# A change to a kernel

A Trainium2 kernel in raw Bass. Each change is traced through the code before it is run; then its result is given, and at the end why.

## The inputs

From the reference program:

~~~python
kernel_name = 'mk_prb_d1_jaxref_r8_603534'
_drawn_inputs = setup_inputs
def setup_inputs(seed: int=0):
    np.random.seed(seed)
    _w = jnp.asarray
    def _L0_attn_setup():
        import jax, jax.numpy as jnp
        import numpy as np
        N_HEAD = 16
        MIN_CTX = 32
        FULL_CTX = 128
        def _pruning_ratio(T):
            if T < MIN_CTX:
                return 1.0
            if T >= FULL_CTX:
                return 0.2
            progress = (T - MIN_CTX) / (FULL_CTX - MIN_CTX)
            return 0.5 - 0.3 * progress
        key = jax.random.key(seed)
        ks = jax.random.split(key, 3)
        B, T, C = (2, 256, 128)
        x = jax.random.normal(ks[0], (B, T, C), jnp.float32)
        w_attn = jax.random.normal(ks[1], (3 * C, C), jnp.float32) * 0.02
        b_attn = jnp.zeros((3 * C,), jnp.float32)
        w_proj = jax.random.normal(ks[2], (C, C), jnp.float32) * 0.02
        b_proj = jnp.zeros((C,), jnp.float32)
        return {'x': x, 'w_attn': w_attn, 'b_attn': b_attn, 'w_proj': w_proj, 'b_proj': b_proj}
    _L0_attn_in = _L0_attn_setup()
    def _L0_ffn_setup():
        import jax, jax.numpy as jnp
        import numpy as np
        B, S, D_MODEL, D_FF, E, R, TOP_K = (4, 256, 128, 512, 8, 16, 2)
        key = jax.random.key(seed)
        ks = jax.random.split(key, 9)
        sd = 1.0 / np.sqrt(D_MODEL)
        return {'hidden_states': jax.random.normal(ks[0], (B, S, D_MODEL), jnp.float32), 'wi': jax.random.normal(ks[1], (D_FF, D_MODEL), jnp.float32) * sd, 'bi': jax.random.normal(ks[2], (D_FF,), jnp.float32) * 0.01, 'wo': jax.random.normal(ks[3], (D_MODEL, D_FF), jnp.float32) * (1.0 / np.sqrt(D_FF)), 'bo': jax.random.normal(ks[4], (D_MODEL,), jnp.float32) * 0.01, 'lora_A': jax.random.normal(ks[5], (E, R, D_MODEL), jnp.float32) * sd, 'lora_B': jax.random.normal(ks[6], (E, D_FF, R), jnp.float32) * 0.02, 'gate_w': jax.random.normal(ks[7], (E, D_MODEL), jnp.float32) * sd, 'gate_b': jax.random.normal(ks[8], (E,), jnp.float32) * 0.01}
    _L0_ffn_in = _L0_ffn_setup()
    _d = {'L0_attn_x': _L0_attn_in['x'], 'L0_attn_w_attn': _L0_attn_in['w_attn'], 'L0_attn_b_attn': _L0_attn_in['b_attn'], 'L0_attn_w_proj': _L0_attn_in['w_proj'], 'L0_attn_b_proj': _L0_attn_in['b_proj'], 'L0_ffn_wi': _L0_ffn_in['wi'], 'L0_ffn_bi': _L0_ffn_in['bi'], 'L0_ffn_wo': _L0_ffn_in['wo'], 'L0_ffn_bo': _L0_ffn_in['bo'], 'L0_ffn_lora_A': _L0_ffn_in['lora_A'], 'L0_ffn_lora_B': _L0_ffn_in['lora_B'], 'L0_ffn_gate_w': _L0_ffn_in['gate_w'], 'L0_ffn_gate_b': _L0_ffn_in['gate_b']}
    _x0 = _d['L0_attn_x']
    _d['L0_attn_x'] = jax.random.normal(jax.random.fold_in(jax.random.key(seed), 1), (8, 512, 128), dtype=_x0.dtype)
    del _x0
    return _d
def setup_inputs(seed=0):
    import zlib
    import numpy as np
    out = dict(_drawn_inputs(seed))
    spreads = {'L0_attn_b_attn': (0.0, 0.531), 'L0_attn_b_proj': (0.0, 0.1)}
    factors = {'L0_attn_w_attn': 8.0,
     'L0_attn_w_proj': 3.586,
     'L0_ffn_bi': 8.0,
     'L0_ffn_bo': 6.371,
     'L0_ffn_gate_b': 23.412}
    for name, (base, spread) in spreads.items():
        noise = np.random.default_rng([zlib.crc32(name.encode()), seed]).standard_normal(out[name].shape)
        drawn = base * np.exp(spread * noise) if base else spread * noise
        out[name] = jnp.asarray(drawn.astype(out[name].dtype))
    for name, factor in factors.items():
        out[name] = (out[name] * factor).astype(out[name].dtype)
    return out
~~~

## The kernel

This version passes the check below. Parts that the changes do not touch are left out, as marked.

~~~python
from contextlib import ExitStack
import concourse.bass as bass
from concourse import mybir
F32 = mybir.dt.float32
BF16 = mybir.dt.bfloat16
ALU = mybir.AluOpType
ACT = mybir.ActivationFunctionType
AX = mybir.AxisListType.X
P = 128
B, T, C = 8, 512, 128
STEPS = 4
NH, HD = 16, 8
NA = T // P
FF, NE, R = 512, 8, 16
NF = FF // P
KEEP = max(1, int(T * 0.2)) - 1
SCALE = 1.0 / HD ** 0.5
EPS = 1e-5
BIG = 1.0e30
MARK = -3.0e38
FAST = 2
SLACK = 8 * FAST
HALVINGS = 8
REACH = 1.25
AIM = KEEP - SLACK / 2 + 0.5
PADS = SLACK
ROUNDS = -(-KEEP // 8)
WIDE = PADS + T
VW = HD + 1
Q_PART = (0, 0, 1, 1, 0, 2)
K_PART = (0, 1, 0, 1, 2, 0)
STACK = 8 * len(Q_PART)
ROWS = 96
UNITS = [(a, h, 4 // w) for a, w in ((0, 1), (1, 2), (2, 4), (3, 4)) for h in range(0, NH, 4 // w)]
NU = len(UNITS)
LAST = [max(u for u in range(NU) if UNITS[u][0] == a) for a in range(NA)]
HEADS_TO = [sum(x[2] for x in UNITS[:u + 1]) for u in range(NU)]
OFF = [P * a * (a + 1) // 2 for a in range(NA + 1)]
FOFF = [sum(T - P * x for x in range(c)) for c in range(NA + 1)]
NS_RING, NT_RING, NM_RING = 3, 2, 2
NA_RING, NP_RING = 6, 4
LAG_T, LAG_P = 3, 6
TAIL = 12
HIDDEN_AT = (14, 18, 22, 26)
FFN_JOBS = [("z", 1, "act"), ("mask0", 2, "dve"), ("mask1", 3, "dve")] + \
    [(f"h{f}{j}", HIDDEN_AT[f] + j, "act") for f in range(NF) for j in range(2)] + \
    [("down", 31, "dve")]
ATT_JOBS = [(f"yt{a}", LAST[a] + LAG_P + 2, "act") for a in range(NA)] + \
    [("proj0", 39, "dve"), ("proj1", LAST[3] + LAG_P + 4, "dve")]
EARLY_JOBS = [("xt", 2, "act"), ("q", 3, "act"), ("k", 4, "act"), ("gate", 8, "dve")]
LATE_JOBS = [(f"s{c}", c, "dve") for c in range(NA)] + [("v", 4, "dve")] + \
    [(f"f{a}", 5 + a, "dve") for a in range(NA)] + [("flag", 31, "dve")]
AHEAD = 10
SEARCH_AT = 9
MARK_AT = SEARCH_AT + 2 * HALVINGS
def early_at(n):
    return NU * n - AHEAD if n else 0
def late_at(n):
    return NU * n + 5 if n else 11
SETUP_JOBS = ["w_attn", "w_in", "w_out", "lora_b", "small", "rows"]
class Plan:
    def __init__(self, steps, preps, setup):
        jobs = [(-1, (name, 0), "act") for name in SETUP_JOBS] if setup else []
        for k in range(steps):
            jobs += [(NU * k + o, (name, k), who) for name, o, who in FFN_JOBS + ATT_JOBS]
        for n in range(preps):
            jobs += [(early_at(n) + o, (name, n), who) for name, o, who in EARLY_JOBS]
            jobs += [(late_at(n) + o, (name, n), who) for name, o, who in LATE_JOBS]
        jobs.sort(key=lambda x: x[0])
        self.at, self.number, self.place, self.reads, self.last = {}, {}, {}, {}, []
        counts = {"act": 0, "dve": 0}
        for i, (t, key, who) in enumerate(jobs):
            self.at.setdefault(t, []).append(key)
            self.number[key] = i
            if key[0][0] == "h" and key[0][2] == "1":
                self.place[key] = self.place[key[0][:2] + "0", key[1]]
# ... lines 77 to 82 left out
def build(nc, x, w_attn, b_attn, w_proj, b_proj, wi, bi, wo, bo, lora_a, lora_b, gate_w, gate_b, out):
    ctx = ExitStack()
    with ctx:
        def sb(name, shape, dt=F32):
            return ctx.enter_context(nc.sbuf_tensor(name, shape, dt))
        def sem(name):
            return ctx.enter_context(nc.semaphore(name))
        ident = sb("ident", [P, P])
        ident16 = sb("ident16", [P, P], BF16)
        ones = sb("ones", [P, T])
        later = sb("later", [P, 2, T])
        causal = sb("causal", [P, P])
        minus_half = sb("minus_half", [P, NA])
        rank = sb("rank", [P, NA, NE])
        ar = sb("ar", [P, NA_RING, T])
        raw = ar[:, :, :].rearrange("p n t -> p (n t)")
        raw_attn = raw[:, 0:384].rearrange("p (t c) -> p t c", t=3)
        raw_wi = raw[:, 384:896].rearrange("p (f c) -> p f c", f=NF)
        raw_wo = raw[:, 896:1408]
        raw_b = raw[:, 1408:1920].rearrange("p (f e r) -> p f e r", f=NF, e=NE)
        raw_a = raw[:, 1920:2048]
        raw_wp = raw[:, 2048:2176]
        raw_gate = sb("raw_gate", [NE, C])
        raw_bi = sb("raw_bi", [NF, P])
        raw_bqk = sb("raw_bqk", [2, P])
        bqk_dh = sb("bqk_dh", [2, P])
        bias_row = sb("bias_row", [1, P + NE])
        bp_row = sb("bp_row", [1, C])
        bo_row = sb("bo_row", [1, C])
        bo2_row = sb("bo2_row", [1, C])
        wq = sb("wq", [C, P])
        wk = sb("wk", [C, P])
        wv = sb("wv", [C, P])
        wi_t = sb("wi_t", [C, FF])
        wo_t = sb("wo_t", [P, NF, C])
        b_t = sb("b_t", [NE * R, FF])
        a_t = sb("a_t", [C, NE * R])
        wp_t = sb("wp_t", [P, C])
        gate_t = sb("gate_t", [C, NE])
        bi_col = sb("bi_col", [P, NF])
        bqk_col = sb("bqk_col", [P, 2])
        bias_b = sb("bias_b", [P, P + NE])
        xs = sb("xs", [P, 2, NA, C])
        stats = sb("stats", [P, NA, 6])
        mv = sb("mv", [P, NA, 2])
        var = sb("var", [P, NA])
        rstd = sb("rstd", [P, NA])
        xn = sb("xn", [P, NA, C])
        xnt = sb("xnt", [C, 2, T])
        qk32 = sb("qk32", [P, 2, T])
        parts = sb("parts", [P, 2, 3, T], BF16)
        qs = sb("qs", [ROWS, 2, NH, T], BF16)
        ks = sb("ks", [ROWS, 2, NH, T], BF16)
        va = sb("va", [P, 2, NA, NH * VW])
        s0 = sb("s0", [P, FOFF[NA]])
        ft = sb("ft", [P, FOFF[NA]])
        nf = sb("nf", [P, OFF[NA]])
        work = sb("work", [P, NA, WIDE])
        junk = sb("junk", [P, 2, T], BF16)
        greatest = sb("greatest", [P, NA])
        halves = sb("halves", [P, HALVINGS, NA])
        cut = sb("cut", [P, NA])
        above = sb("above", [P, NA])
        step_to = sb("step_to", [P, NA])
        count = sb("count", [P, NA])
        bad = sb("bad", [P, 2, NA])
        flag = sb("flag", [1, 1])
        flag_i = sb("flag_i", [1, 1], mybir.dt.int32)
        pads01 = sb("pads01", [P, NA, PADS])
        query = sb("query", [P, NA])
        reach = sb("reach", [P, NA])
        all_low = sb("all_low", [P, NA])
        few = sb("few", [P, NA])
        pad_no = sb("pad_no", [P, NA, PADS])
        top8 = sb("top8", [P, NA, 8])
        mask = sb("mask", [P, 2, OFF[NA]])
        logit = sb("logit", [P, NA, NE])
        less = sb("less", [P, NA, NE + 1])
        expd = sb("expd", [P, NA, NE + 1])
        eq = sb("eq", [P, NA, NE])
        tie = sb("tie", [P, NA, NE])
        hot = sb("hot", [P, 2, NA, NE])
        best = sb("best", [P, 4, NA])
        den = sb("den", [P, NA])
        vsum = sb("vsum", [P, 2, NA])
        rest = sb("rest", [P, 2, T])
        hot_x = sb("hot_x", [P, 2, 2, NA, NE * R], BF16)
        z = sb("z", [P, T])
        zm = sb("zm", [P, 2, T])
        h = sb("h", [P, 4, T])
        hsum = sb("hsum", [P, NF, T])
        down = sb("down", [P, NA, C])
        mx = sb("mx", [P, NA_RING, 4])
        pr = sb("pr", [P, NP_RING, T])
        rec = sb("rec", [P, NH])
        y = sb("y", [P, NA, NH, HD])
        yt = sb("yt", [P, NA, P])
        res = sb("res", [P, NA, C])
        def bank(name):
            return ctx.enter_context(nc.psum_tensor(name, [P, 512], F32))
        ps_s = [bank(f"ps_s{i}") for i in range(NS_RING)]
        ps_t = [bank(f"ps_t{i}") for i in range(NT_RING)]
        ps_o = bank("ps_o")
        ps_m = [bank(f"ps_m{i}") for i in range(NM_RING)]
        names = ["w_in", "x_in", "const", "w_prep", "scored", "masked", "shifted", "turned", "weighed",
# ... lines 188 to 205 left out
        def run_block(i, steps, preps, setup=False):
            plan = Plan(steps, preps, setup)
            into = (lambda n: 0) if setup else (lambda n: (n + 1) % 2)
            end = NU * max(steps, preps) + TAIL
            def early(t):
                return [(n, t - early_at(n)) for n in range(preps) if t >= early_at(n)]
            def late(t):
                return [(n, t - late_at(n)) for n in range(preps) if t >= late_at(n)]
            def full(name, k):
                return plan.number[name, k] + 1
            def wait_full(eng, name, k):
                eng.wait_ge(m_full, full(name, k))
            def wait_read(eng, name, k):
                who, n = plan.reads[name, k]
                eng.wait_ge(act_read if who == "act" else dve_read, n)
            def m_bank(name, k):
                return ps_m[plan.place[name, k] % NM_RING]
            with nc.Block() as block:
                def store(sp, k, part):
                    wait_read(sp, ("proj0", "proj1")[part], k)
                    lo, hi = ((0, NA - 1), (NA - 1, NA))[part]
                    b = i * STEPS + k
                    sp.dma_start(out_d[bass.ds(b, 1), :, lo:hi, :].rearrange("o p a c -> p (o a) c"),
                                 res[:, lo:hi, :]).then_inc(stored, 16)
                @block.sync
                def _(sp):
# ... lines 232 to 249 left out
                    def fetch(n):
                        if n >= 1:
                            wait_read(sp, "down", n - 1)
                        b = i * STEPS + (1 + n)
                        if n == STEPS - 1:
                            b = (B - STEPS) - i * (B - STEPS)
                        sp.dma_start(xs[:, into(n), :, :],
                                     x_d[bass.ds(b, 1)].rearrange("o p a c -> p (o a) c")).then_inc(x_in, 16)
                    if not setup:
                        fetch(0)
                    for k in range(max(steps, preps)):
                        if k < preps:
                            for t in range(2):
# ... lines 263 to 268 left out
                                for j in range(len(part)):
                                    sp.dma_start(stack[8 * j:8 * j + 8, into(k), :, :], parts[:, t, part[j], :])\
                                        .then_inc(stacked, 16)
                        if k >= 1 and steps:
# ... lines 273 to 282 left out
                def _(pool):
                    chain = [0]
                    def link(ins):
                        chain[0] += 1
                        ins.then_inc(pool_chain, 1)
                        pool.wait_ge(pool_chain, chain[0])
                    if setup:
# ... lines 290 to 307 left out
                        link(nc.gpsimd.iota(pad_no[:, :, :], pattern=[[0, NA], [1, PADS]], base=0, channel_multiplier=0,
                                            allow_small_or_imprecise_dtypes=True))
                        nc.gpsimd.memset(va[:, :, :, :], 1.0).then_inc(const, 1)
                    def pool_early(n, e):
                        if e == 0:
# ... lines 313 to 326 left out
                    def pool_late(n, e):
# ... lines 328 to 332 left out
                        if MARK_AT + 7 <= e < MARK_AT + 7 + NA:
# ... lines 334 to 338 left out
                            if not setup:
                                pool.wait_ge(masked, NH * NA * n)
                            nc.gpsimd.tensor_tensor(mask[:, into(n), OFF[a]:OFF[a + 1]], nf[:, OFF[a]:OFF[a + 1]],
                                                    work[:, a, PADS:PADS + P * (a + 1)], ALU.add)\
                                .then_inc(mask_done, 1)
                    for t in range(end):
                        k, o = divmod(t, NU)
                        if k < steps:
                            a, h0, g = UNITS[o]
                            w = P * (a + 1)
                            for j in range(g):
                                col = ar[:, t % NA_RING, w * j:w * j + w]
                                pool.wait_ge(masked, NH * NA * k + HEADS_TO[o] - g + j + 1)
                                nc.gpsimd.tensor_scalar(col, col, -1.0, mx[:, t % NA_RING, j:j + 1], ALU.mult, ALU.add)\
                                    .then_inc(shifted, 1)
# ... lines 354 to 366 left out
                def _(act):
                    chain = [0]
                    def link(ins):
                        chain[0] += 1
                        ins.then_inc(act_chain, 1)
                    def copy(dst, src, name, k, last=True, **kw):
                        ins = nc.scalar.activation(dst, src, ACT.Identity, **kw)
                        ins.then_inc(act_read if last else act_chain, 1)
                    if setup:
                        wait_full(act, "w_attn", 0)
                        m = m_bank("w_attn", 0)
                        copy(wq[:, :].rearrange("c (d h) -> c d h", d=HD), m[:, 0:128].rearrange("c (h d) -> c d h", d=HD),
                             "w_attn", 0, False)
                        copy(wk[:, :].rearrange("c (d h) -> c d h", d=HD),
                             m[:, 128:256].rearrange("c (h d) -> c d h", d=HD), "w_attn", 0, False)
                        copy(wv[:, :], m[:, 256:384], "w_attn", 0)
                        wait_full(act, "w_in", 0)
# ... lines 384 to 398 left out
                    def act_early(n, e):
                        if e == 9:
# ... lines 401 to 404 left out
                            for j in range(2):
                                nc.scalar.activation(
                                    hot_x[:, into(n), j].rearrange("p a (e r) -> p (a e) r", r=R),
                                    hot[:, j].rearrange("p a (e o) -> p (a e) o", o=1).to_broadcast([P, NA * NE, R]),
                                    ACT.Identity).then_inc(hot_wide, 1)
# ... lines 410 to 413 left out
                    def act_late(n, e):
                        if SEARCH_AT <= e < MARK_AT and (e - SEARCH_AT) % 2 == 0:
                            r = (e - SEARCH_AT) // 2
                            act.wait_ge(halved, (HALVINGS + 1) * n + r + 1)
                            if r == 0:
                                act.wait_ge(nf_done, NA * (n + 1))
                            for a in (2, 3):
                                nc.scalar.activation(junk[:, a - 2, 0:P * (a + 1)], nf[:, OFF[a]:OFF[a + 1]], ACT.Sign,
                                                     bias=cut[:, a:a + 1], scale=-1.0, accum_out=above[:, a:a + 1])\
                                    .then_inc(counted, 1)
                    for t in range(end):
                        k, o = divmod(t, NU)
                        for name, n in plan.at.get(t, []):
                            if plan.reads[name, n][0] != "act":
                                continue
                            wait_full(act, name, n)
                            m = m_bank(name, n)
                            if name == "xt":
                                if n >= 1 and not setup:
                                    wait_full(act, f"h{NF - 1}1", n - 1)
                                copy(xnt[:, into(n), :], m[:, :], name, n)
                            elif name in ("q", "k"):
                                j = ("q", "k").index(name)
# ... lines 437 to 461 left out
                        if 0 <= u < NU * steps:
                            a, h0, g = UNITS[u % NU]
                            act.wait_ge(turned, u + 1)
                            if u >= NP_RING:
                                act.wait_ge(summed, u - NP_RING + 1)
                            w = P * (a + 1) * g
                            nc.scalar.activation(pr[:, u % NP_RING, 0:w], ps_t[u % NT_RING][:, 0:w], ACT.Exp, scale=-1.0)\
                                .then_inc(weighed, 1)
                        for n, e in early(t):
                            act_early(n, e)
                        for n, e in late(t):
                            act_late(n, e)
                @block.tensor
                def _(pe):
                    def fill(name, n):
# ... lines 477 to 479 left out
                        m = m_bank(name, n)
                        c = into(n)
                        if name == "w_attn":
                            pe.wait_ge(w_in, 16 * 16)
                            pe.wait_ge(const, 1)
                            for j in range(3):
                                last = nc.tensor.transpose(m[:, P * j:P * j + P], raw_attn[:, j, :], ident[:, :])
                        elif name == "w_in":
                            for f in range(NF):
                                last = nc.tensor.transpose(m[:, P * f:P * f + P], raw_wi[:, f, :], ident[:, :])
                        elif name == "w_out":
                            for f in range(NF):
                                last = nc.tensor.transpose(m[:, P * f:P * f + P], raw_wo[:, P * f:P * f + P], ident[:, :])
                        elif name == "lora_b":
                            for f in range(NF):
                                last = nc.tensor.transpose(m[:, P * f:P * f + P],
                                                           raw_b[:, f].rearrange("p e r -> p (e r)"), ident[:, :])
                        elif name == "small":
                            nc.tensor.transpose(m[:, 0:P], raw_a, ident[:, :])
                            nc.tensor.transpose(m[:, P:2 * P], raw_wp, ident[:, :])
                            nc.tensor.transpose(m[:, 256:264], raw_gate[:, :], ident[0:NE, 0:NE])
                            nc.tensor.transpose(m[:, 264:268], raw_bi[:, :], ident[0:NF, 0:NF])
                            pe.wait_ge(w_prep, 3)
                            last = nc.tensor.transpose(m[:, 268:270], bqk_dh[:, :], ident[0:2, 0:2])
                        elif name == "rows":
                            last = nc.tensor.matmul(m[:, 0:P + NE], ones[0:1, 0:P], bias_row[:, :], start=True, stop=True)
                        elif name == "xt":
                            pe.wait_ge(xn_done, NA * (n + 1))
                            for a in range(NA):
                                last = nc.tensor.transpose(m[:, P * a:P * a + P], xn[:, a, :], ident[:, :])
                        elif name in ("q", "k"):
                            wait_read(pe, "xt", n)
                            last = nc.tensor.matmul(m[:, :], (wq if name == "q" else wk)[:, :], xnt[:, c, :],
                                                    start=True, stop=True)
                        elif name == "v":
                            for a in range(NA):
                                last = nc.tensor.matmul(m[:, P * a:P * a + P], xnt[:, c, P * a:P * a + P], wv[:, :],
                                                        start=True, stop=True)
                        elif name == "gate":
                            if setup:
                                wait_read(pe, "small", 0)
                            for a in range(NA):
                                last = nc.tensor.matmul(m[:, NE * a:NE * a + NE], xnt[:, c, P * a:P * a + P], gate_t[:, :],
                                                        start=True, stop=True)
                        elif name[0] == "s":
                            j = int(name[1])
                            pe.wait_ge(stacked, 192 * (n + 1))
                            last = nc.tensor.matmul(m[:, 0:T - P * j], ks[:, c, 0, P * j:P * j + P], qs[:, c, 0, P * j:T],
                                                    start=True, stop=True)
                        elif name == "flag":
                            pe.wait_ge(sel, n + 1)
                            last = nc.tensor.matmul(m[0:1, 0:NA], ones[:, 0:1], bad[:, 0, :], start=True, stop=True)
                        elif name[0] == "f":
                            a = int(name[1])
                            pe.wait_ge(scanned, NA * (n + 1))
                            for j in range(a + 1):
                                at = FOFF[j] + P * (a - j)
                                last = nc.tensor.transpose(m[:, P * j:P * j + P], ft[:, at:at + P], ident[:, :])
                        elif name == "z":
                            last = nc.tensor.matmul(m[:, :], a_t[:, :], xnt[:, n % 2, :], start=True, stop=True)
                        elif name[0:4] == "mask":
                            j = int(name[4])
                            for a in range(NA):
                                last = nc.tensor.matmul(m[:, P * a:P * a + P], hot_x[:, n % 2, j, a, :], ident16[:, :],
                                                        start=True, stop=True)
                        elif name[0] == "h":
                            f, j = int(name[1]), int(name[2])
                            wait_read(pe, f"mask{j}", n)
                            if j == 0:
                                nc.tensor.matmul(m[:, :], wi_t[:, P * f:P * f + P], xnt[:, n % 2, :], start=True, stop=False)
                            else:
                                wait_read(pe, f"h{f}0", n)
                            last = nc.tensor.matmul(m[:, :], b_t[:, P * f:P * f + P], zm[:, j, :], start=False, stop=True,
                                                    skip_group_check=(j == 1))
                        elif name == "down":
                            pe.wait_ge(h_sum, NF * (n + 1))
                            for a in range(NA):
                                for f in range(NF):
                                    nc.tensor.matmul(m[:, P * a:P * a + P], hsum[:, f, P * a:P * a + P], wo_t[:, f, :],
                                                     start=(f == 0), stop=False)
                                last = nc.tensor.matmul(m[:, P * a:P * a + P], ones[0:1, 0:P], bo2_row[:, :],
                                                        start=False, stop=True)
                        elif name[0:2] == "yt":
                            a = int(name[2])
                            pe.wait_ge(normed, NA * n + a + 1)
                            last = nc.tensor.transpose(m[:, 0:P], y[:, a, :, :].rearrange("p h d -> p (h d)"), ident[:, :])
                        elif name[0:4] == "proj":
                            lo, hi = ((0, NA - 1), (NA - 1, NA))[int(name[4])]
                            wait_read(pe, f"yt{hi - 1}", n)
                            for a in range(lo, hi):
                                at = P * (a - lo)
                                nc.tensor.matmul(m[:, at:at + P], yt[:, a, :], wp_t[:, :], start=True, stop=False)
                                last = nc.tensor.matmul(m[:, at:at + P], ones[0:1, 0:P], bp_row[:, :],
                                                        start=False, stop=True)
                        last.then_inc(m_full, 1)
                    def score(u):
                        k, o = divmod(u, NU)
                        a, h0, g = UNITS[o]
                        w = P * (a + 1)
                        if o == 0 and k >= 1:
                            pe.wait_ge(stacked, 192 * k)
                        if u >= NS_RING:
                            kk, oo = divmod(u - NS_RING, NU)
                            pe.wait_ge(masked, NH * NA * kk + HEADS_TO[oo])
                        for j in range(g):
                            last = nc.tensor.matmul(ps_s[u % NS_RING][:, w * j:w * j + w], qs[:, k % 2, h0 + j, P * a:P * a + P],
                                                    ks[:, k % 2, h0 + j, 0:w], start=True, stop=True)
                        last.then_inc(scored, 1)
                    def turn(u):
                        k, o = divmod(u, NU)
                        a, h0, g = UNITS[o]
                        pe.wait_ge(shifted, NH * NA * k + HEADS_TO[o])
                        if u >= NT_RING:
                            pe.wait_ge(weighed, u - NT_RING + 1)
                        for j in range(g * (a + 1)):
                            last = nc.tensor.transpose(ps_t[u % NT_RING][:, P * j:P * j + P],
                                                       ar[:, u % NA_RING, P * j:P * j + P], ident[:, :])
                        last.then_inc(turned, 1)
                    def weigh(u):
                        k, o = divmod(u, NU)
                        a, h0, g = UNITS[o]
                        pe.wait_ge(weighed, u + 1)
                        if h0 == 0 and NA * k + a >= 1:
                            pe.wait_ge(normed, NA * k + a)
                        for j in range(g):
                            hh = h0 + j
                            for c in range(a + 1):
                                at = P * ((a + 1) * j + c)
                                last = nc.tensor.matmul(ps_o[:, VW * hh:VW * hh + VW], pr[:, u % NP_RING, at:at + P],
                                                        va[:, k % 2, c, VW * hh:VW * hh + VW], start=(c == 0), stop=(c == a))
                        last.then_inc(summed, 1)
                    if setup:
                        for name in SETUP_JOBS:
                            fill(name, 0)
                    for t in range(end):
                        for name, n in plan.at.get(t, []):
                            fill(name, n)
                        if t < NU * steps:
                            score(t)
                        if 0 <= t - LAG_T < NU * steps:
                            turn(t - LAG_T)
                        if 0 <= t - LAG_P < NU * steps:
                            weigh(t - LAG_P)
                @block.vector
                def _(dve):
                    chain = [0]
                    def link(ins):
                        chain[0] += 1
                        ins.then_inc(dve_chain, 1)
                        dve.wait_ge(dve_chain, chain[0])
                    if setup:
                        for stack in (qs, ks):
                            nc.vector.memset(stack[:, 0].rearrange("p h t -> p (h t)").bitcast(F32), 0.0)\
                                .then_inc(zeroed, 1)
                        nc.vector.memset(ones[:, :], 1.0).then_inc(w_prep, 1)
                        for e in range(NE):
                            link(nc.vector.memset(rank[:, :, e:e + 1], float(NE - e)))
                        dve.wait_ge(w_in, 16 * 16)
                        nc.vector.tensor_copy(bqk_dh[:, :].rearrange("t (d h) -> t d h", d=HD),
                                              raw_bqk[:, :].rearrange("t (h d) -> t d h", d=HD)).then_inc(w_prep, 1)
                        nc.vector.tensor_scalar(bo2_row[:, :], bo_row[:, :], 2.0, None, ALU.mult).then_inc(w_prep, 1)
                    def constants():
                        for stack in (qs, ks):
                            nc.vector.memset(stack[:, 1].rearrange("p h t -> p (h t)").bitcast(F32), 0.0)\
                                .then_inc(zeroed, 1)
                        dve.wait_ge(const, 2)
                        link(nc.vector.reciprocal(reach[:, :], query[:, :]))
                        link(nc.vector.tensor_scalar(reach[:, :], reach[:, :], REACH * KEEP, 1.0, ALU.mult, ALU.min))
                        link(nc.vector.tensor_scalar(all_low[:, :], query[:, :], KEEP + 0.5, None, ALU.is_lt))
                        for a in range(NA):
                            w = P * (a + 1)
                            link(nc.vector.memset(few[:, a:a + 1], float(w - AIM if a < 2 else w - 2 * AIM)))
                    def moments(n):
                        c = into(n)
                        dve.wait_ge(x_in, 16 * (n + 1))
                        for a in range(NA):
# ... lines 656 to 664 left out
                    def normalise(n):
                        dve.wait_ge(rooted, n + 1)
                        if n >= 1:
                            wait_full(dve, "xt", n - 1)
                        for a in range(NA):
                            nc.vector.tensor_scalar(xn[:, a, :], xs[:, into(n), a, :], mv[:, a, 0:1], rstd[:, a:a + 1],
                                                    ALU.subtract, ALU.mult).then_inc(xn_done, 1)
                    def wide(col):
                        return col.rearrange("p (a o) -> p a o", o=1).to_broadcast([P, NA, NE])
                    def choose(j):
                        link(nc.vector.tensor_reduce(best[:, j, :], logit[:, :, :], AX, ALU.max))
                        link(nc.vector.tensor_tensor(eq[:, :, :], logit[:, :, :], wide(best[:, j, :]), ALU.is_equal))
                        link(nc.vector.tensor_tensor(tie[:, :, :], eq[:, :, :], rank[:, :, :], ALU.mult))
                        link(nc.vector.tensor_reduce(best[:, 2 + j, :], tie[:, :, :], AX, ALU.max))
                        ins = nc.vector.tensor_tensor(hot[:, j], tie[:, :, :], wide(best[:, 2 + j, :]), ALU.is_equal)
                        return ins
# ... lines 681 to 700 left out
                    def share(n):
                        dve.wait_ge(exp_done, n + 1)
                        link(nc.vector.tensor_reduce(den[:, :], expd[:, :, 0:NE], AX, ALU.add))
                        link(nc.vector.reciprocal(den[:, :], den[:, :]))
                        c = into(n)
                        link(nc.vector.tensor_scalar(vsum[:, c, :], expd[:, :, NE:NE + 1].rearrange("p a o -> p (a o)"),
                                                     1.0, None, ALU.add))
                        link(nc.vector.tensor_tensor(vsum[:, c, :], vsum[:, c, :], den[:, :], ALU.mult))
# ... lines 709 to 724 left out
                    def search_start(n):
                        dve.wait_ge(dve_read, plan.reads[f"f{NA - 1}", n][1])
                        link(nc.vector.tensor_tensor(step_to[:, :], greatest[:, :], reach[:, :], ALU.mult))
                        for r in range(HALVINGS):
                            link(nc.vector.tensor_scalar(halves[:, r, :], step_to[:, :], 0.5 ** (r + 1), None, ALU.mult))
                        nc.vector.tensor_copy(cut[:, :], halves[:, 0, :]).then_inc(halved, 1)
                    def search_count(n, r):
                        dve.wait_ge(halved, (HALVINGS + 1) * n + r + 1)
                        if r == 0:
                            dve.wait_ge(nf_done, NA * (n + 1))
                            if n >= 1:
                                dve.wait_ge(mask_done, NA * n)
                        for a in (0, 1):
                            w = P * (a + 1)
                            chain[0] += 1
                            nc.vector.tensor_scalar(work[:, a, PADS:PADS + w], nf[:, OFF[a]:OFF[a + 1]], cut[:, a:a + 1],
                                                    None, ALU.is_lt, ALU.add, accum_out=above[:, a:a + 1])\
                                .then_inc(dve_chain, 1)
                    def search_step(n, r):
                        dve.wait_ge(dve_chain, chain[0])
                        dve.wait_ge(counted, 2 * HALVINGS * n + 2 * (r + 1))
                        link(nc.vector.tensor_tensor(step_to[:, :], above[:, :], few[:, :], ALU.is_ge))
                        link(nc.vector.scalar_tensor_tensor(out=step_to[:, :], in0=step_to[:, :], scalar=-0.5,
                                                            in1=halves[:, r, :], op0=ALU.add, op1=ALU.mult))
                        nc.vector.tensor_tensor(cut[:, :], cut[:, :], step_to[:, :], ALU.add).then_inc(halved, 1)
                    def under_threshold(n):
                        dve.wait_ge(halved, (HALVINGS + 1) * (n + 1))
                        link(nc.vector.scalar_tensor_tensor(out=cut[:, :], in0=all_low[:, :], scalar=-BIG / 10,
                                                            in1=cut[:, :], op0=ALU.mult, op1=ALU.add))
                        for a in range(NA):
                            chain[0] += 1
                            nc.vector.tensor_scalar(work[:, a, PADS:PADS + P * (a + 1)], nf[:, OFF[a]:OFF[a + 1]],
                                                    cut[:, a:a + 1], None, ALU.is_ge, ALU.add,
                                                    accum_out=count[:, a:a + 1]).then_inc(dve_chain, 1)
                    def in_reach():
                        dve.wait_ge(dve_chain, chain[0])
                        link(nc.vector.tensor_scalar(bad[:, 0, :], count[:, :], KEEP + 0.5, None, ALU.is_gt))
                        link(nc.vector.scalar_tensor_tensor(out=bad[:, 1, :], in0=all_low[:, :], scalar=1000.0,
                                                            in1=count[:, :], op0=ALU.mult, op1=ALU.add))
                        link(nc.vector.tensor_scalar(bad[:, 1, :], bad[:, 1, :], KEEP - SLACK - 0.5, None, ALU.is_lt))
                        nc.vector.tensor_tensor(bad[:, 0, :], bad[:, 0, :], bad[:, 1, :], ALU.add).then_inc(sel, 1)
                        link(nc.vector.tensor_scalar(count[:, :], count[:, :], SLACK - KEEP, None, ALU.add))
                        link(nc.vector.tensor_tensor(pads01[:, :, :], pad_no[:, :, :],
                                                     count[:, :].rearrange("p (a o) -> p a o", o=1)
                                                     .to_broadcast([P, NA, PADS]), ALU.is_lt))
                        link(nc.vector.tensor_scalar(work[:, :, 0:PADS], pads01[:, :, :], 3.1e38, MARK, ALU.mult, ALU.add))
                    def marks():
                        for a in range(NA):
                            chain[0] += 1
                            data = work[:, a, PADS:PADS + P * (a + 1)]
                            nc.vector.scalar_tensor_tensor(out=data, in0=data, scalar=MARK, in1=nf[:, OFF[a]:OFF[a + 1]],
                                                           op0=ALU.mult, op1=ALU.add).then_inc(dve_chain, 1)
                        dve.wait_ge(dve_chain, chain[0])
                    def one_round():
                        for a in range(NA):
                            chain[0] += 1
                            nc.vector.max(top8[:, a, :], work[:, a, 0:PADS + P * (a + 1)]).then_inc(dve_chain, 1)
                        for a in range(NA):
                            dve.wait_ge(dve_chain, chain[0] - (NA - 1) + a)
                            row = work[:, a, 0:PADS + P * (a + 1)]
                            nc.vector.match_replace(row, top8[:, a, :], row, MARK).then_inc(dve_chain, 1)
                        chain[0] += NA
                        dve.wait_ge(dve_chain, chain[0])
                    def rounds_from_scratch(n):
                        wait_full(dve, "flag", n)
                        nc.vector.tensor_reduce(flag[:, :], m_bank("flag", n)[0:1, 0:NA], AX, ALU.add).then_inc(dve_read, 1)
                        dve.wait_ge(dve_read, plan.reads["flag", n][1])
                        link(nc.vector.tensor_copy(flag_i[:, :], flag[:, :]))
                        failed = dve.value_load(flag_i[0:1, 0:1])
                        with dve.If(failed > 0):
                            dve.sem_clear(again)
                            nc.vector.memset(work[:, :, 0:PADS], MARK).then_inc(again, 1)
                            dve.wait_ge(again, 1)
                            nc.vector.memset(work[:, :, 0:8 * ROUNDS - KEEP], 1.0e37).then_inc(again, 1)
                            for a in range(NA):
                                nc.vector.tensor_copy(work[:, a, PADS:PADS + P * (a + 1)], nf[:, OFF[a]:OFF[a + 1]])\
                                    .then_inc(again, 1)
                            dve.wait_ge(again, 2 + NA)
                            with dve.Fori(0, ROUNDS):
                                dve.sem_clear(again)
                                for a in range(NA):
                                    nc.vector.max(top8[:, a, :], work[:, a, 0:PADS + P * (a + 1)]).then_inc(again, 1)
                                for a in range(NA):
                                    dve.wait_ge(again, a + 1)
                                    row = work[:, a, 0:PADS + P * (a + 1)]
                                    nc.vector.match_replace(row, top8[:, a, :], row, MARK).then_inc(again, 1)
                                dve.wait_ge(again, 2 * NA)
                    def penalties():
                        for a in range(NA):
                            data = work[:, a, PADS:PADS + P * (a + 1)]
                            nc.vector.tensor_scalar(data, data, MARK / 2, -BIG, ALU.is_gt, ALU.mult).then_inc(selected, 1)
                    for t in range(end):
                        k, o = divmod(t, NU)
                        for name, n in plan.at.get(t, []):
                            if plan.reads[name, n][0] != "dve":
                                continue
                            m = m_bank(name, n)
                            if name == "v":
                                wait_full(dve, name, n)
                                if setup:
                                    wait_read(dve, "rows", 0)
                                    dve.wait_ge(const, 2)
                                elif n >= 1:
                                    dve.wait_ge(summed, NU * n)
                                for a in range(NA):
                                    ins = nc.vector.tensor_tensor(
                                        va[:, into(n), a, :].rearrange("p (h d) -> p h d", d=VW)[:, :, 0:HD],
                                        m[:, P * a:P * a + P].rearrange("p (h d) -> p h d", d=HD),
                                        bias_b[:, 0:P].rearrange("p (h d) -> p h d", d=HD), ALU.add)
                                ins.then_inc(dve_read, 1)
                            elif name == "gate":
                                route(n)
                            elif name[0] == "s":
                                forget(n, int(name[1]))
                            elif name == "flag":
                                rounds_from_scratch(n)
                            elif name[0] == "f":
                                a = int(name[1])
                                wait_full(dve, name, n)
                                if n >= 1 and a == 0:
                                    dve.wait_ge(mask_done, NA * n)
                                nc.vector.tensor_scalar(nf[:, OFF[a]:OFF[a + 1]], m[:, 0:P * (a + 1)], -1.0, None,
                                                        ALU.mult, ALU.min, accum_out=greatest[:, a:a + 1])\
                                    .then_inc(dve_read, 1)
                            elif name[0:4] == "mask":
                                j = int(name[4])
                                wait_full(dve, name, n)
                                wait_read(dve, "z", n)
                                if n >= 1:
                                    wait_full(dve, f"h{NF - 1}1", n - 1)
                                nc.vector.tensor_tensor(zm[:, j, :], m[:, :], z[:, :], ALU.mult).then_inc(dve_read, 1)
                            elif name == "down":
                                wait_full(dve, name, n)
                                for a in range(NA):
                                    ins = nc.vector.scalar_tensor_tensor(
                                        out=down[:, a, :], in0=m[:, P * a:P * a + P], scalar=vsum[:, n % 2, a:a + 1],
                                        in1=xs[:, n % 2, a, :], op0=ALU.mult, op1=ALU.add)
                                ins.then_inc(dve_read, 1)
                            elif name[0:4] == "proj":
                                lo, hi = ((0, NA - 1), (NA - 1, NA))[int(name[4])]
                                wait_full(dve, name, n)
                                wait_read(dve, "down", n)
                                if n >= 1:
                                    dve.wait_ge(stored, 32 * n)
                                nc.vector.tensor_tensor(res[:, lo:hi, :].rearrange("p a c -> p (a c)"),
                                                        m[:, 0:P * (hi - lo)],
                                                        down[:, lo:hi, :].rearrange("p a c -> p (a c)"), ALU.add)\
                                    .then_inc(dve_read, 1)
                        if k < steps:
                            a, h0, g = UNITS[o]
                            w = P * (a + 1)
                            dve.wait_ge(scored, t + 1)
                            if t >= NA_RING:
                                dve.wait_ge(turned, t - NA_RING + 1)
                            if h0 == 0 and k >= 1:
                                dve.wait_ge(mask_done, NA * (k - 1) + a + 1)
                            for j in range(g):
                                nc.vector.tensor_tensor_reduce(
                                    out=ar[:, t % NA_RING, w * j:w * j + w], in0=ps_s[t % NS_RING][:, w * j:w * j + w],
                                    in1=mask[:, k % 2, OFF[a]:OFF[a + 1]], scale=1.0, scalar=MARK, op0=ALU.add, op1=ALU.max,
                                    accum_out=mx[:, t % NA_RING, j:j + 1]).then_inc(masked, 1)
                        for kk in range(steps):
                            for a in range(NA):
                                if t == NU * kk + LAST[a] + LAG_P:
                                    dve.wait_ge(summed, NU * kk + LAST[a] + 1)
                                    if kk >= 1:
                                        wait_full(dve, f"yt{a}", kk - 1)
                                    o3 = ps_o[:, 0:NH * VW].rearrange("p (h d) -> p h d", d=VW)
                                    link(nc.vector.reciprocal(rec[:, :].rearrange("p (h o) -> p h o", o=1),
                                                              o3[:, :, HD:VW]))
                                    nc.vector.tensor_tensor(
                                        y[:, a, :, :], o3[:, :, 0:HD],
                                        rec[:, :].rearrange("p (h o) -> p h o", o=1).to_broadcast([P, NH, HD]), ALU.mult)\
                                        .then_inc(normed, 1)
                        for n, e in early(t):
                            if e == 0:
                                moments(n)
                                if setup:
                                    constants()
                            if e == 1:
                                normalise(n)
                            if e == 10:
                                share(n)
                        for n, e in late(t):
                            if e == SEARCH_AT - 1:
                                search_start(n)
                            if SEARCH_AT <= e < MARK_AT:
                                (search_step if (e - SEARCH_AT) % 2 else search_count)(n, (e - SEARCH_AT) // 2)
                            if e == MARK_AT:
                                under_threshold(n)
                            if e == MARK_AT + 1:
                                in_reach()
                            if e == MARK_AT + 2:
                                marks()
                            if MARK_AT + 3 <= e < MARK_AT + 3 + FAST:
                                one_round()
                            if e == 32:
                                penalties()
            with nc.Block() as clear:
                @clear.sync
                def _(sp):
                    for one in s.values():
                        sp.sem_clear(one)
        run_block(0, 0, 1, setup=True)
        with nc.Fori(0, B // STEPS) as i:
            run_block(i, STEPS, STEPS)
_INS = ['L0_attn_x', 'L0_attn_w_attn', 'L0_attn_b_attn', 'L0_attn_w_proj', 'L0_attn_b_proj', 'L0_ffn_wi', 'L0_ffn_bi',
        'L0_ffn_wo', 'L0_ffn_bo', 'L0_ffn_lora_A', 'L0_ffn_lora_B', 'L0_ffn_gate_w', 'L0_ffn_gate_b']
def kernel(**inputs):
    import numpy as _np
    import concourse.bacc as _bacc
    from concourse import mybir as _mybir
    from concourse.bass_utils import run_bass_kernel_spmd as _run
    nc = _bacc.Bacc("TRN2", target_bir_lowering=False, num_devices=1)
    arrays, args = {}, []
    for name in _INS:
        a = _np.ascontiguousarray(inputs[name])
        arrays[f"in_{name}"] = a
        args.append(nc.dram_tensor(f"in_{name}", a.shape, _mybir.dt.from_np(a.dtype), kind="ExternalInput").ap())
    out = nc.dram_tensor("out", (8, 512, 128), _mybir.dt.float32, kind="ExternalOutput").ap()
# ... lines 945 to 948 left out
~~~

## The check

Each version is built for the chip and then run in the instruction-level simulator with its race detector on. The run must end, and the outputs must be finite and agree with the reference within bounds. A version can fail by a data race, a semaphore race, a deadlock, NaN or inf, wrong values, a read of memory that it has not written, or a refusal by the build. The simulator fills memory that was never written with NaN and refuses most reads of bytes that still belong to an earlier tile. The race detector takes semaphore waits and drains, with what follows from them, as order. Queue order serves between TensorE's matmuls and transposes, except in the row-tile case below; on another engine it does not order a compute instruction's write after an earlier compute instruction's read, whatever the distance. It also counts as data races, when nothing orders them, two engines on one PSUM bank and 32-partition quadrant, reads included; two matmuls from different row tiles of one tiling mode into one bank and quadrant; and two Pool instructions in which different Q7 cores both read or both write the same 16 partitions, the cores being counted from each operand's start partition. A wait on an engine's compute instruction covers its earlier compute instructions. Most reads of SBUF or PSUM bytes last written under another tensor's name are refused, padding included.

## Change 1, to the kernel above

~~~diff
--- before.py
+++ after.py
@@ -27,6 +27,7 @@
 ROUNDS = -(-KEEP // 8)
 WIDE = PADS + T
 VW = HD + 1
+OW = 512 // NH
 Q_PART = (0, 0, 1, 1, 0, 2)
 K_PART = (0, 1, 0, 1, 2, 0)
 STACK = 8 * len(Q_PART)
@@ -133,7 +134,7 @@
         parts = sb("parts", [P, 2, 3, T], BF16)
         qs = sb("qs", [ROWS, 2, NH, T], BF16)
         ks = sb("ks", [ROWS, 2, NH, T], BF16)
-        va = sb("va", [P, 2, NA, NH * VW])
+        va = sb("va", [P, 2, NA, (NH - 1) * VW + OW])
         s0 = sb("s0", [P, FOFF[NA]])
         ft = sb("ft", [P, FOFF[NA]])
         nf = sb("nf", [P, OFF[NA]])
@@ -828,7 +829,7 @@
                                     dve.wait_ge(summed, NU * n)
                                 for a in range(NA):
                                     ins = nc.vector.tensor_tensor(
-                                        va[:, into(n), a, :].rearrange("p (h d) -> p h d", d=VW)[:, :, 0:HD],
+                                        va[:, into(n), a, 0:NH * VW].rearrange("p (h d) -> p h d", d=VW)[:, :, 0:HD],
                                         m[:, P * a:P * a + P].rearrange("p (h d) -> p h d", d=HD),
                                         bias_b[:, 0:P].rearrange("p (h d) -> p h d", d=HD), ALU.add)
                                 ins.then_inc(dve_read, 1)
@@ -889,7 +890,7 @@
                                     dve.wait_ge(summed, NU * kk + LAST[a] + 1)
                                     if kk >= 1:
                                         wait_full(dve, f"yt{a}", kk - 1)
-                                    o3 = ps_o[:, 0:NH * VW].rearrange("p (h d) -> p h d", d=VW)
+                                    o3 = ps_o[:, :].rearrange("p (h d) -> p h d", d=OW)
                                     link(nc.vector.reciprocal(rec[:, :].rearrange("p (h o) -> p h o", o=1),
                                                               o3[:, :, HD:VW]))
                                     nc.vector.tensor_tensor(
~~~

### Trace

1. The diff, hunk by hunk.
 - `OW = 512 // NH` is a new constant: 512 // 16 = 32.
 - `va` changes its last dimension from `NH * VW` = 144 to `(NH - 1) * VW + OW` = 135 + 32 = 167.
 - The `v` job writes through `va[:, into(n), a, 0:NH * VW]`, then the same `(h d)` view with d = 9.
 - `o3` becomes `ps_o[:, :]` viewed as 16 groups of `OW` = 32 columns, instead of `ps_o[:, 0:144]` as 16 groups of 9.
 - The matmuls in `weigh`, the `reciprocal` and the `normed` multiply keep their printed text. No semaphore is touched.

2. Space for `va`. It grows from 2·4·144·4 = 4608 to 2·4·167·4 = 5344 bytes per partition, or 736 more. The large printed buffers (`qs`, `ks` 16 KiB each, `ar` 12 KiB, `mask` 10 KiB, `h`, `hsum`, `pr` 8 KiB each and the rest) come to roughly 175–180 KiB. The Trainium skill's SBUF page gives about 208 KiB usable, so the growth fits with room to spare.

3. Who writes the new columns 144..166 of `va`? `nc.gpsimd.memset(va[:, :, :, :], 1.0).then_inc(const, 1)` covers the whole tensor, both halves. The setup `v` job waits `dve.wait_ge(const, 2)`; whether that count includes this memset depends partly on left-out Pool lines, but the count and the wait are unaltered. `weigh` reads up to column 9·15 + 9 = 144, so 144..166 are never read at all.

4. The `v` write. The slice `0:144` splits into 16 groups of 9, and `[:, :, 0:HD]` writes 8 of each group. Head 15 lands at 135..142, and column 143 keeps the 1.0. These are the same element positions within each row as before. `m` and `bias_b` both have 128 elements as 16 by 8, so the shapes agree. This place is sound.

5. The width of `o3`. `ps_o` is [P, 512] fp32, so 512 = 16·32 splits exactly, and `o3[:, :, 8:9]` has shape [128, 16, 1], matching `rec`. `o3[:, :, 0:8]` matches `y[:, a, :, :]`. There is one PSUM input to each of these VectorE instructions, the output is in SBUF, and the addresses are 4-byte aligned. The operands are legal, and the build has no visible cause to refuse them.

6. Do the columns read through `o3` match those that TensorE writes? `weigh` writes `ps_o[:, VW * hh:VW * hh + VW]`, with VW = 9. Head 0 goes to 0..8, head 1 to 9..17, head 7 to 63..71, head 15 to 135..143. The reader expects head 0 at 0..8, head 1 at 32..40, head 4 at 128..136, head 5 at 160..168 and head 15 at 480..488. Only head 0 agrees.

7. First read by hand. `UNITS` gives a = 0 four units with g = 4, so `LAST[0]` = 3, and the first evacuation comes at t = 3 + `LAG_P` = 9. It waits `summed` ≥ 4. By then units 0..3 have written all heads, columns 0..143 and nothing else. The reciprocal reads 8, 40, 72, 104, 136, then 168, 200, ..., 488. Columns 40, 72, 104 and 136 hold parts of other heads; 168 and above are unwritten.

8. Does anything else write `ps_o` above 143? The printed matmuls into it are those of `weigh` alone. The other fills go to `ps_m`, `ps_s` or `ps_t`, each a separate bank. The PSUM page says a `first_mm` clears only bits and leaves data, and only addressed columns are written, so `start=(c == 0)` does not initialise the rest. A middle trip, a = 2 at unit 27, and the last, unit 43 of step 3, write the same 0..143.

9. Ordering of the changed read. The wait on `summed` precedes the reciprocal, and the next row block waits `normed` before its first matmul. Widening the read within one bank adds no overlapping access. A bank race is closed by that pair.

10. Weighing. The read of never-written columns 168..488 of `ps_o` is certain, at t = 9 of the first loop body, before any store. Those bytes would be NaN filler, and if carried on, NaN would reach `rec`, `y` and the output; the wrong heads in 40..136 would only matter later. The read of unwritten PSUM is the first fault met, so the forecast is a refused or uninitialised read, with NaN as the nearest alternative name for it.

Verdict before the run: it reads memory that it has not written, or goes out of bounds (chance of passing: 2 in 100).

### Result

The version read memory that it had not written, or went out of bounds.

~~~text
RuntimeError: Attempt to read data for psum tensor ps_o (id: 6) accessed memory that's partially uninitialized
~~~

## Trying a fix

Steps 6 to 8 found it: the message's `ps_o` is read through `o3` at 32-column spacing, while `weigh` fills only columns 0..143. `weigh` must write `OW` columns at `OW * hh`, reading `va` from `VW * hh`, which its 167 columns allow.

~~~diff
--- before.py
+++ after.py
@@ -607,6 +607,6 @@
                             for c in range(a + 1):
                                 at = P * ((a + 1) * j + c)
-                                last = nc.tensor.matmul(ps_o[:, VW * hh:VW * hh + VW], pr[:, u % NP_RING, at:at + P],
-                                                        va[:, k % 2, c, VW * hh:VW * hh + VW], start=(c == 0), stop=(c == a))
+                                last = nc.tensor.matmul(ps_o[:, OW * hh:OW * hh + OW], pr[:, u % NP_RING, at:at + P],
+                                                        va[:, k % 2, c, VW * hh:VW * hh + OW], start=(c == 0), stop=(c == a))
                         last.then_inc(summed, 1)
                     if setup:
~~~

The 16 heads now write all 512 columns of the one bank, and each group's first nine hold what `o3` reads. Head 15 reads `va` columns 135..166, inside 167, with the tail set to 1.0 by the Pool memset. The extra sums are finite and unread. Groups stay disjoint and finish in turn, and the waits on `summed` and `normed` still bracket them. The remaining risk is a left-out use of either layout, which is small. Chance of passing: 94 in 100.

The patched version passed the check.

The pass confirms the cause of step 6: once the writer follows the `OW` layout, the read is covered. The patch cures the fault, with no wait added and the `va` widening kept. Of the 32 columns a head writes, 23 are never read, which is the price. The passing run bears out neither the narrower write of `VW` columns nor left-out lines one by one, and the patched version was not run on a chip.

## Why change 1 failed

The check's rule against reading unwritten PSUM decides the case. Before the change, `o3` was a stride-`VW` view of the same 144 columns that `weigh` writes, and the wait on `summed` made sure that all of them were there.

A chip would be harmed too, by the code's arithmetic: head 1 would take columns 32..40, which belong to heads 3 and 4. The Trainium skill's PSUM page adds that nothing resets old data.

The trace in hindsight. The forecast was right, by the right cause; steps 6 and 7 decided it by setting stride 9 against stride 32.

Step 2 is false twice. "`qs`, `ks` 16 KiB each": 2·16·512·2 bytes is 32 KiB each. "roughly 175–180 KiB" with "room to spare": the printed buffers sum to about 205 KiB against about 208 KiB, under 3 KiB left before any allocation in left-out lines. The message comes from a run's read, so the build did accept the space, which settles that doubt.

Step 3's `const` count rested partly on left-out lines. Its remark that columns 144..166 of `va` are never read held for the failing version; the patched version reads them for head 15 and passes. Step 8 could see only printed writers of `ps_o`; the message confirms that columns were unwritten.

To carry over. When a change alters the stride of a PSUM view, compare it with the column slices of every instruction that fills that bank, and list which columns the first read touches that nothing has written, or that hold another group's values.
